# A change to a kernel

A Trainium2 kernel in raw Bass. Each change is traced through the code before it is run; then its result is given, and at the end why.

## The inputs

From the reference program:

~~~python
kernel_name = 'mk_gnn_resnorm_d4_gnn_r8_3c7a00'
~~~

The reference program's inputs, by name, type and shape:

~~~text
x: float32 [6250, 128]
src: int32 [100000]
dst: int32 [100000]
edge_attr_8: float32 [100000, 8]
edge_weight: float32 [100000]
L0_gnn_W1: float32 [128, 128]
L0_gnn_b1: float32 [128]
L0_gnn_W2: float32 [128, 128]
L0_gnn_b2: float32 [128]
L0_gnn_W3: float32 [128, 128]
L0_gnn_b3: float32 [128]
L0_gnn_Wl: float32 [128, 128]
L0_gnn_bl: float32 [128]
L1_gnn_W1_self: float32 [128, 128]
L1_gnn_W1_neigh: float32 [128, 128]
L1_gnn_b1: float32 [128]
L1_gnn_W2_self: float32 [128, 128]
L1_gnn_W2_neigh: float32 [128, 128]
L1_gnn_b2: float32 [128]
L2_gnn_enc_w1: float32 [128, 128]
L2_gnn_enc_b1: float32 [128]
L2_gnn_enc_w2: float32 [128, 128]
L2_gnn_enc_b2: float32 [128]
L2_gnn_conv_w: float32 [5, 128, 128]
L2_gnn_gru_wih: float32 [384, 128]
L2_gnn_gru_whh: float32 [384, 128]
L2_gnn_gru_bih: float32 [384]
L2_gnn_gru_bhh: float32 [384]
L2_gnn_dec_w1: float32 [128, 128]
L2_gnn_dec_b1: float32 [128]
L2_gnn_dec_w2: float32 [128, 128]
L2_gnn_dec_b2: float32 [128]
L3_gnn_W: float32 [128, 128]
L3_gnn_b: float32 [128]
~~~

## The kernel

This version passes the check below. Parts that the changes do not touch are left out, as marked.

~~~python
from collections import namedtuple
from contextlib import ExitStack, contextmanager
import concourse.bass as bass
from concourse import mybir
F32, BF16, F16 = mybir.dt.float32, mybir.dt.bfloat16, mybir.dt.float16
I32, U16 = mybir.dt.int32, mybir.dt.uint16
ALU, ACT, AX = mybir.AluOpType, mybir.ActivationFunctionType, mybir.AxisListType.X
ds = bass.ds
P = 128
D = 128
N = 6250
E = 100000
CHUNKS = -(-N // P)
NP = CHUNKS * P
TAIL = N - (CHUNKS - 1) * P
STEPS = 5
EPS = 1e-5
ARENA = 49088
TB = 16
B = P * TB
NB = -(-E // B)
TILES = NB * TB
EDGES = TILES * P
EQ_PAIR = (TB + 1) * P
EQ_FAR = TB * P
EQ_SLOT = EQ_FAR * (TB // 2 + 1)
DUMP = NP * NP
SPARE = 2 * P * TB
ZONES = 36
ZONE = 256
ZONE_COUNT = -(-NP // ZONE)
PER_BATCH = 16 * TB
AHEAD = 16
LAST_TILES = -(-(E - (NB - 1) * B) // P)
HALF_UP = (CHUNKS + 1) // 2
ORDER = [NB - 1] + [t - d for t in range(NB - 2, 8, -4) for d in (1, 3, 0, 2)] + [7, 5, 2, 4, 1, 6, 3, 0]
PAD_EDGES = EDGES - E
PAD_AT = B - PAD_EDGES
KEY_BIT = 0x50000000
DVE_ROWS = 6
BANK = 512
UC = 4
UNITS = -(-CHUNKS // UC)
PAD = UNITS * UC
BLOCKS = UNITS
SWEEPS = ((0, 4, 0), (4, 3, 4), (7, 3, 0), (10, 3, 4))
SPLIT = len(SWEEPS) - 1
DOWNWARD = ((9, 4, 0), (5, 4, 4), (1, 4, 0), (0, 1, 4))
LAST_BANKS = (7, 3)
OUT_LAG = 2
ENC_LAG = 2
HEAD_BANKS = (0, 1, 2, 3)
HEAD_TURNED = 7
HEAD_LAPS = 4
SLOT = 4 * BANK
LAP = 8
LAPS = (CHUNKS - 1) // LAP
USED0 = LAP
SAGE_STAGE = 4
DENSE_BANKS = ((0, 1), (4, 5), (5, 6), (5,))
SAGE_BANKS = (((0, 1, 2),), ((4, 5, 6),), ((5, 6, 7),), ((5, 6, 7),))
GROUP = 3
GROUPS = (CHUNKS - 1) // GROUP
EARLY_ORDER = tuple(range(5 * UC, CHUNKS)) + tuple(range(UC, 5 * UC)) + tuple(range(UC))
EARLY_SWEEPS = ((5, 4, 0), (9, 4, 4), (2, 3, 0), (0, 2, 4))
EARLY_LAPS = {"gcn": (4,), "sage": (5,)}
LN_SCALE = 1024.0
LN_BOUND = 11.5
WEIGHTS = ("W1", "W2", "W3T", "Wl", "W1s", "W1n", "W2s", "W2n", "E1T", "E2T", "D1T", "D2T", "L3W",
           "wihT0", "wihT1", "wihT2", "whhT0", "whhT1", "whhT2", "cT0", "cT1", "cT2", "cT3", "cT4")
ROWS = ("b1", "b2", "bl", "sb1", "sb2", "db2", "b4")
COLS = ("b3", "eb1", "eb2", "bi0", "bi1", "bi2", "bh0", "bh1", "bh2", "db1")
def block_width(b):
    return min(BANK, NP - b * BANK)
def walk(eng, lead, main, after):
    lead(0, 0)
    main(0, 0)
    with eng.Fori(0, (UNITS - 1) // 2) as i:
        for q in (1, 0):
            j = 2 * i + (2 - q)
            lead(j, q)
            after(2 * i + (1 - q), 1 - q)
            main(j, q)
    after(UNITS - 1, 0)
# ... lines 85 to 97 left out
def nothing(j, q):
    pass
class Count:
    def __init__(self, eng, sem):
        self.eng, self.sem, self.n, self.over = eng, sem, 0, None
    def mark(self, ins):
        ins.then_inc(self.sem, 1)
        self.n += 1
    def value(self, back=0):
        n = self.n - back
        return n if self.over is None else self.over[0] * self.over[1] + n
    def wait(self, back=0):
        self.eng.wait_ge(self.sem, self.value(back))
    @contextmanager
    def loop(self, start, end, per):
        base = self.n
        with self.eng.Fori(start, end) as i:
            self.over, self.n = (i, per), base - start * per
            yield i
            assert self.n == base - start * per + per, (self.n, base, per)
        self.over, self.n = None, base + (end - start) * per
# ... lines 119 to 138 left out
def build_adjacency(nc, io, sems, persist, take, at, psum, c_added):
# ... lines 140 to 166 left out
    V = take(P, [TILES, 4], BF16)
# ... lines 168 to 183 left out
    def row_start(j):
        return j * EQ_PAIR if j < TB // 2 else (TB - 1 - j) * EQ_PAIR + (j + 1) * P
    def block_of(j, i):
        at = row_start(j) + (i - j) * P
        return slice(at, at + P)
    def own_at(i):
        return i if i < TB // 2 else TB // 2 + TB - 1 - i
# ... lines 191 to 201 left out
        for table, of, zeroed, zone in ((W_rows, zero, w_zeroed, ZONE), (C_rows, z16, c_zeroed, BANK)):
# ... lines 203 to 223 left out
    def scalar(act):
        for to, of in ((row_ends[:, 0, :], io["src"]), (row_ends[:, 1, :], io["dst"])):
            act.dma_start(to, of.rearrange("(p t) -> p t", t=TILES)).then_inc(s["rows_in"], 16)
        for to, of in ((ends[:, 1, :], io["dst_t"]), (ends[:, 0, :], io["src_t"]), (w, io["ew_t"])):
            act.dma_start(to, of).then_inc(s["edges_in"], 16)
        act.wait_ge(s["key_set"], 1)
        act.dma_start(keys.rearrange("(p t) -> p t", t=TILES), row_key).then_inc(s["keys_out"], 16)
        act.wait_ge(s["keys_out"], 16)
        rows = keys.rearrange("(b e) -> b e", e=B)
        def load_keys(b):
            act.dma_start(krow[:, b % 2, :].bitcast(I32),
                          rows[b:b + 1, :].to_broadcast([P, B])).then_inc(row_in[b % 2], 16)
# ... lines 236 to 240 left out
        def distance(b, u):
            j, slot = DVE_ROWS + u, b % 2
            n = b * late + u
            if n >= 2:
                act.wait_ge(s["late_rows"], n - 1)
            act.activation(apart[:, u % 2, 0:(TB - j) * P], krow[:, slot, j * P:], ACT.Square,
                           bias=keyf[:, b * TB + j:b * TB + j + 1], scale=-1.0).then_inc(s["apart_set"], 1)
        def equality(b, u):
            j, slot = DVE_ROWS + u, b % 2
            at = row_start(j)
            act.wait_ge(s["apart_set"], b * late + u + 1)
            act.activation(Eq[:, slot, at:at + (TB - j) * P], apart[:, u % 2, 0:(TB - j) * P], ACT.Relu,
                           bias=one[:, 0:1], scale=-1.0,
                           accum_out=total[:, b % 3, j:j + 1]).then_inc(s["late_rows"], 1)
# ... lines 255 to 269 left out
    def gpsimd(pool):
# ... lines 271 to 281 left out
        for k, (first, n, _) in enumerate(DOWNWARD[:SPLIT]):
            pool.memset(limits[:, k:k + 1], float(first * BANK)).then_inc(s["ramps"], 1)
        pool.wait_ge(s["ramps"], 7 + SPLIT)
        pool.memset(ident, 1.0).then_inc(s["ident_set"], 1)
# ... lines 286 to 314 left out
        def link(ins):
            step.mark(ins)
            step.wait()
        dve.memset(zero, 0.0).then_inc(s["zero_set"], 1)
        dve.memset(persist["x_nm"][:, CHUNKS - 1:, :].rearrange("p a b -> p (a b)"), 0.0).then_inc(s["x_pad_set"], 1)
        def cells(to, of_src, of_dst, high, keep_high=None, keep_low=None):
            link(dve.tensor_scalar(to, of_src, float(CHUNKS), None, ALU.mult))
            link(dve.tensor_scalar(high, of_dst, 7, None, ALU.logical_shift_right))
            if keep_high is not None:
                dve.tensor_copy(keep_high, high)
            link(dve.tensor_tensor(to, to, high, ALU.add))
            link(dve.tensor_scalar(to, to, 7, None, ALU.logical_shift_left))
            link(dve.tensor_scalar(high, of_dst, P - 1, None, ALU.bitwise_and))
            if keep_low is not None:
                dve.tensor_copy(keep_low, high)
            link(dve.tensor_tensor(to, to, high, ALU.bitwise_or))
# ... lines 331 to 388 left out
        def compare_rows(b, slot):
            dve.wait_ge(row_in[slot], 16 * (b // 2 + 1))
            if b >= 2:
                dve.wait_ge(s["batch_counted"], b - 1)
            for j in range(DVE_ROWS):
                at = row_start(j)
                ins = dve.tensor_scalar(Eq[:, slot, at:at + (TB - j) * P], krow[:, slot, j * P:],
                                        keyf[:, b * TB + j:b * TB + j + 1], None, ALU.is_equal, ALU.add,
                                        accum_out=total[:, b % 3, j:j + 1])
            ins.then_inc(s["row_used"], 1)
# ... lines 399 to 483 left out
def waited(pool, tick, ticked, n):
    if n:
        pool.wait_ge(ticked, n)
    pool.tensor_tensor(tick[:, 1:2], tick[:, 0:1], tick[:, 0:1], ALU.add).then_inc(ticked, 1)
def tiles_of(b):
    return TB if b < NB - 1 else LAST_TILES
def adds_landed(parity):
    return AHEAD + 16 * sum(tiles_of(b) for b in range(parity, NB, 2))
def batch_before(pool, flight, flight_set, b):
    if b == 0:
        return None
    if b == 1:
        pool.wait_ge(flight_set, 1)
    return pool.value_load(flight[0:1, b - 1:b], min_val=AHEAD, max_val=PER_BATCH * (NB // 2 + 1))
def add_column(pool, table, idx, values, t, of=None):
    of = t if of is None else of
    return pool.indirect_dma_start(table, bass.IndirectOffsetOnAxis(idx[:, t:t + 1], 0), values[:, of:of + 1], None,
                                   compute_op=ALU.add)
def stage_list():
    stages = [("start", None, (True, None, True)), ("gcn", 0, (True, None, True)), ("gcn", 1, (True, None, True)),
              ("gcn", 2, (False, "ln", False)),
              ("sage", 0, (False, 0, False)),
              ("enc", 1, (False, 1, False))]
    stages += [("gru", n, (False, 1, False)) for n in range(STEPS - 1)]
    return stages + [("out", None, (False, "ln", True))]
def last_layer(stages):
    last = Bases()
    for stage in stages:
        last.advance(*stage)
    last.units = units_before(stages, len(stages))
    return last
LEADS = (("start", None), ("gcn", 2))
AFTERS = (("gcn", 0), ("sage", 0))
def sweeps_of(name, arg):
    return DOWNWARD if (name, arg) in LEADS else EARLY_SWEEPS if (name, arg) in AFTERS else SWEEPS
def early_units():
    return [j for sweep in range(len(DOWNWARD)) for j in range(DOWNWARD[sweep][0], sum(DOWNWARD[sweep][:2]))]
def early_units_of(sweep):
    first, n, _ = DOWNWARD[sweep]
    return range(first, first + n)
def sage_banks(j):
    sweep = next(i for i in range(len(DOWNWARD)) if j in early_units_of(i))
    return SAGE_BANKS[sweep][j % len(SAGE_BANKS[sweep])]
def early_parts(name):
    return [1 + laps * LAP for laps in EARLY_LAPS[name]]
def early_before(name, arg, sweep):
    if (name, arg) in LEADS and sweep == SPLIT:
        return sum(early_parts(AFTERS[LEADS.index((name, arg))][0]))
    return sum(early_parts(name)[sweep + 1:]) if (name, arg) in AFTERS else 0
def begun(name, arg, sweep):
    return (name, arg) in AFTERS and sweep < len(EARLY_LAPS[name])
def dense_bank(j):
    sweep = next(i for i in range(len(DOWNWARD)) if j in early_units_of(i))
    return DENSE_BANKS[sweep][j % len(DENSE_BANKS[sweep])]
def early_chunk(place):
    return EARLY_ORDER[place]
def headed(stages, k):
    return k < len(stages) and stages[k][0] in ("gru", "out")
def bases_before(stages, k):
    base = Bases()
    for stage in stages[:k]:
        base.advance(*stage)
    return base
def kept_before(stages, k):
    return 1 + UNITS * sum(((n, a) in (("gcn", 2), ("enc", 1)) or n == "gru") for n, a, _ in stages[:k])
def blocks_of(sweep):
    first, n, _ = SWEEPS[sweep]
    return range(first, first + n)
def chunks_of(j):
    return UC if j < UNITS - 1 else CHUNKS - UC * (UNITS - 1)
class Bases:
    def __init__(self):
        self.products = self.read = self.seconds = 1
        self.features = self.inputs = self.gates = self.norms = 0
        self.used, self.laps, self.firsts, self.selfs, self.sum_dve, self.sum_act, self.copied = USED0, 0, 0, 0, 0, 0, 0
    def advance(self, name, arg, feeds):
        has = lambda *names: UNITS if name in names else 0
        self.products += has("gcn", "sage", "enc", "gru", "out")
        self.seconds += has("sage", "enc") + (UNITS if (name, arg) in
                                                           [("gcn", 2)] + [("gru", n) for n in range(STEPS - 1)] else 0)
        self.features += UNITS if feeds else 0
        self.inputs += has("gcn", "enc") if (name, arg) not in AFTERS else 0
        self.gates += has("gru", "out")
        self.norms += UNITS if (name, arg) in (("gcn", 2), ("enc", 1)) or name == "out" else 0
        self.read += has("gcn", "sage", "enc", "gru", "out")
def run_layers(nc, io, sems, persist, take, at, psum, c_added):
# ... lines 570 to 623 left out
    landed = [sems(f"landed{i}") for i in range(LAP + 1)]
# ... lines 625 to 627 left out
    def unit(ap, j):
        return ap[:, ds(j * BANK, BANK)]
    def nodes(ap, j):
        return ap[:, ds(j * UC, UC), :]
    def region(k):
        return 1 if 0 < k < SAGE_STAGE else 0
    def sums_to(k):
        return side[1 - region(k)]
    def summed(k):
        return sums_to(k - 1) if k else None
    def parts_of(k):
        return halves[region(k)]
    def features_of(k):
        return side[region(k)].rearrange("p (c f) -> p c f", f=D)
    def half(parts, part, j):
        return parts[:, ds(j, 1), part, :].rearrange("p a x -> p (a x)")
    def out_nodes(n):
        return unit_out[:, n % 2]
    def bank_nm(b):
        return psum[:, b, :].rearrange("p (c f) -> p c f", f=D)
# ... lines 648 to 656 left out
        for k, (name, arg, feeds) in enumerate(stages):
# ... lines 658 to 660 left out
                def keep(j, q):
                    pool.wait_ge(s["unit_set"], j + (before + 1))
                    if bias is None:
                        ins = pool.tensor_copy(nodes(x_nm, j), unit_out[:, q])
                    else:
                        ins = pool.tensor_tensor(nodes(x_nm, j), unit_out[:, q],
                                                 bias.unsqueeze(1).to_broadcast([P, UC, D]), ALU.add)
                    ins.then_inc(s["kept"], 1)
                walk(pool, nothing, keep, nothing)
    def sync(sp):
        used, wide_before = USED0, True
        sp.wait_ge(built, 1)
        sp.wait_ge(ready_set, 1)
        for k, (name, arg, feeds) in enumerate(stages):
# ... lines 675 to 679 left out
            if wide_before and not wide:
                sp.wait_ge(s["chunk_used"], used)
            added = w_added if k == 0 else c_added if wide_before and not wide else None
            wide_before = wide
            for sweep, (first, n, _) in enumerate(sweeps_of(name, arg)):
                c0 = first * BANK
                width = min(n * BANK, NP - c0)
                def load(c, slot):
                    sp.dma_start(ring[:, slot, 0:width], table[ds(c * P, P), c0:c0 + width]) \
                        .then_inc(landed[slot], 16)
                rest = begun(name, arg, sweep)
                if used > CHUNKS and not rest:
                    sp.wait_ge(s["chunk_used"], used - CHUNKS + 1)
                if (name, arg) in LEADS and sweep == SPLIT:
                    after = AFTERS[LEADS.index((name, arg))]
                    for part, (block, blocks, _) in zip(early_parts(after[0]), sweeps_of(*after)):
                        for place in range(part):
                            slot = LAP if place == 0 else (place - 1) % LAP
                            if place:
                                sp.wait_ge(s["chunk_used"], used + place - LAP + 1)
                            if place == 2 and k == 0:
                                sp.wait_ge(landed[LAP], 16 * (sweep + 1))
                            if place > 2 and k == 0:
                                sp.wait_ge(landed[(place - 3) % LAP], 16 * (LAPS * SPLIT + (place - 3) // LAP + 1))
                            sp.dma_start(ring[:, slot, 0:blocks * BANK],
                                         table[ds(early_chunk(place) * P, P), block * BANK:(block + blocks) * BANK]) \
                                .then_inc(landed[slot], 16)
                        used += part
                        sp.wait_ge(s["chunk_used"], used - part + 1)
                if added:
                    least = [adds_landed(u) for u in range(2)]
                    if sweep < SPLIT:
                        least = [sp.value_load(ready[sweep:sweep + 1, u:u + 1], min_val=PER_BATCH, max_val=most)
                                 for u, most in enumerate(least)]
                    for u in range(2):
                        sp.wait_ge(added[u], least[u])
                if rest:
                    part = early_parts(name)[sweep]
                    for place in range(part, CHUNKS):
                        sp.wait_ge(s["chunk_used"], used + place - part + 1 - LAP + 1)
                        load(early_chunk(place), (place - 1) % LAP)
                    used += CHUNKS - part
                    continue
                load(0, LAP)
                if k == 0 and sweep < SPLIT:
                    laps = LAPS * sweep
                    for c in range(1, CHUNKS):
                        slot, lap = (c - 1) % LAP, laps + (c - 1) // LAP
                        sp.wait_ge(s["chunk_used"], used + c - LAP + 1)
                        if c == 2:
                            sp.wait_ge(landed[LAP], 16 * (sweep + 1))
                        if c > 2:
                            sp.wait_ge(landed[(c - 3) % LAP], 16 * (laps + (c - 3) // LAP + 1))
                        load(c, slot)
                    used += CHUNKS
                    continue
                if (name, arg) in LEADS and sweep == SPLIT:
                    for g in range(GROUPS):
                        sp.wait_ge(s["chunk_used"], used + (g - LAP + 2 if g < LAP else GROUP * (g - LAP + 1) + 1))
                        c = 1 + g * GROUP
                        sp.dma_start(ring[:, g % LAP, 0:GROUP * width].rearrange("p (k w) -> p k w", w=width),
                                     table[c * P:(c + GROUP) * P, c0:c0 + width].rearrange("(k p) w -> p k w", p=P)) \
                            .then_inc(landed[g % LAP], 16)
                    used += CHUNKS
                    continue
                with sp.Fori(0, LAPS) as i:
                    for u in range(LAP):
                        sp.wait_ge(s["chunk_used"], i * LAP + (used + u - LAP + 2))
                        load(i * LAP + (u + 1), u)
                used += CHUNKS
        sp.wait_ge(s["out_written"], 16 * UNITS)
    def tensor(pe):
        base = Bases()
# ... lines 753 to 755 left out
        pe.matmul(psum[:, 6, 0:D], wt["W3T"], wt["Wl"], start=True, stop=True).then_inc(s["seconds"], 1)
        pe.matmul(psum[:, 5, 0:D], b3wide, wt["Wl"], start=True, stop=True).then_inc(s["chunk_used"], USED0)
        for k, (name, arg, feeds) in enumerate(stages):
            fm, to, parts, h_nm = summed(k), sums_to(k), parts_of(k), features_of(k)
# ... lines 760 to 763 left out
            def wait_read(j, behind):
                if isinstance(j, int) and j < behind:
                    return
                pe.wait_ge(s["products_read"], j + (base.read + 1 - behind))
            def products(j, q):
# ... lines 769 to 782 left out
                elif name in ("gru", "out"):
# ... lines 784 to 787 left out
                    elif name == "gru" and not (isinstance(j, int) and j < 2):
                        pe.wait_ge(s["seconds_read"], j + (base.seconds - 1))
                    gate_products(j, (4, 5, 6))
                    if name == "gru" and isinstance(j, int) and j == 1:
                        pe.wait_ge(s["seconds_read"], base.seconds + 1)
                    last_gate(j, 7)
            def gate_products(j, banks):
                for gate in range(2):
                    pe.matmul(psum[:, banks[gate], :], gates[:, gate * D:(gate + 1) * D], unit(fm, j),
                              start=True, stop=False)
                    pe.matmul(psum[:, banks[gate], :], wt[f"whhT{gate}"], unit(h_fm, j), start=False,
                              stop=True).then_inc(s["probs_in"], 1)
                pe.matmul(psum[:, banks[2], :], wt["whhT2"], unit(h_fm, j), start=True, stop=True)
            def last_gate(j, bank):
                pe.matmul(psum[:, bank, :], gates[:, 2 * D:], unit(fm, j), start=True, stop=True) \
                    .then_inc(s["products"], 1)
            def seconds(j, q):
                def wait_second(behind):
                    if isinstance(j, int) and j < behind:
                        return
                    pe.wait_ge(s["seconds_read"], j + (base.seconds + 1 - behind))
                if (name, arg) == ("gcn", 2) or name == "enc":
                    bank = 6 + q
# ... lines 811 to 816 left out
                    pe.wait_ge(s["unit_set"], j + (base_units + 1))
                    if not (isinstance(j, int) and j == UNITS - 1):
                        pe.wait_ge(s["gates_set"], 2 * j + (2 * base.gates + 3))
                    else:
                        wait_second(1)
                    for c in range(UC):
                        ins = pe.transpose(psum[:, 4, c * P:(c + 1) * P],
                                           unit_out[:, q].rearrange("p c f -> p (c f)")[:, c * P:(c + 1) * P], ident)
                    ins.then_inc(s["seconds"], 1)
            def chunk(c, slot, sweep, arrivals, begin=False, unit_of=None, at_=None, of=None, offset=0):
                first, n, bank = sweeps_of(*(of or (name, arg)))[sweep]
                held, (u_, w_) = parts_of(SAGE_STAGE) if of else parts, at_ or divmod(c, UC)
                still = wide and (k == 0 and sweep > 0 or of is not None)
                pe.wait_ge(landed[slot], arrivals)
                if wide and not still:
                    pe.wait_ge(s["chunk_set"], c + (base.copied + 1))
                elif unit_of is not None:
                    pe.wait_ge(s["features_set"], unit_of)
                ring = ring32 if wide else ring16
                slot32 = LAP - 1 if slot == LAP else slot
                for part in range(1 if wide else 2):
                    for b in range(n):
                        width = block_width(first + b)
                        lhs = features_of(1 if of else 0)[:, c, :] if still else \
                            chunk32[:, slot32, :] if wide else half(held, part, u_)[:, w_ * P:(w_ + 1) * P]
                        ins = pe.matmul(psum[:, bank + b, 0:width], lhs, ring[:, slot, offset + b * BANK:offset + b * BANK + width],
                                        start=begin and part == 0, stop=False, skip_group_check=True)
                ins.then_inc(s["chunk_used"], 1)
            def dense(j, ahead):
                n = early_units().index(j)
                if n >= 2:
                    pe.wait_ge(s["products_read"], ahead.read + n - 1)
                for c in range(UC):
                    ins = pe.matmul(psum[:, dense_bank(j), c * D:(c + 1) * D],
                                    summed(1)[:, j * BANK + c * P:j * BANK + (c + 1) * P], wt["W1"], start=True, stop=True)
                ins.then_inc(s["products"], 1)
            def sage_products(j, ahead):
                n = early_units().index(j)
                pe.wait_ge(s["products_read"], ahead.read + n)
                near, own, _ = sage_banks(j)
                for c in range(UC):
                    sl, nodes_ = slice(c * D, (c + 1) * D), slice(j * BANK + c * P, j * BANK + (c + 1) * P)
                    pe.matmul(psum[:, own, sl], h_fm[:, nodes_], wt["W1s"], start=True, stop=True)
                    ins = pe.matmul(psum[:, near, sl], summed(SAGE_STAGE)[:, nodes_], wt["W1n"], start=True, stop=True)
                ins.then_inc(s["products"], 1)
            def sage_turned(j, ahead, before):
                n = early_units().index(j)
                pe.wait_ge(s["seconds_read"], ahead.seconds + n)
                pe.wait_ge(s["unit_set"], before + n + 1)
                for c in range(UC):
                    ins = pe.transpose(psum[:, sage_banks(j)[2], c * P:(c + 1) * P], out_nodes(n)[:, c, :], ident)
                ins.then_inc(s["seconds"], 1)
            def last_product(j):
                if j >= 2:
                    pe.wait_ge(s["products_read"], last.read + j - 1)
                for c in range(chunks_of(j)):
                    ins = pe.matmul(psum[:, LAST_BANKS[j % 2], c * D:(c + 1) * D],
                                    to[:, (j * UC + c) * P:(j * UC + c + 1) * P], wt["L3W"], start=True, stop=True)
                ins.then_inc(s["products"], 1)
            def own_features(sweep):
                first, n, bank = sweeps_of(name, arg)[sweep]
                for c in range(first * UC, min((first + n) * UC, CHUNKS)):
                    to = psum[:, bank + c // UC - first, c % UC * P:c % UC * P + P]
                    for part in range(1 if wide else 2):
                        lhs = h_nm[:, c, :] if wide else parts[:, c // UC, part, c % UC * P:c % UC * P + P]
                        ins = pe.matmul(to, lhs, ident if wide else ident16, start=False, stop=False,
                                        skip_group_check=True)
                ins.then_inc(s["selfs_added"], 1)
            wide, scale, selfs = feeds
            laps = base.laps
            feat = base.features
            def run(i, q, c0):
                for u in range(4):
                    c = c0 + u
                    need = (i * 2 + (q + (u == 3))) + (feat + 1)
                    chunk(c, 4 * q + u, 0, 16 * i + 16 * (laps + 1), False, need, (2 * i + (q + (u + 1) // UC), (u + 1) % UC))
            def early_spell(place, ahead, of, sweep=0, past=0):
                c = early_chunk(place)
                slot, lap = (LAP, base.firsts) if place == 0 else ((place - 1) % LAP, base.laps - past + (place - 1) // LAP)
                chunk(c, slot, sweep, 16 * (lap + 1), place == 0, ahead.features + early_units().index(c // UC) + 1,
                      of=of)
            def spell(c):
                if 0 <= c < CHUNKS:
                    slot, lap = (LAP, base.firsts) if c == 0 else ((c - 1) % LAP, laps + (c - 1) // LAP)
                    chunk(c, slot, 0, 16 * (lap + 1), c == 0, feat + c // UC + 1)
            def encoded(j, q):
                seconds(j, q)
                spell((j - 1) * UC - ENC_LAG + 1)
                pe.wait_ge(s["seconds_read"], j + (base.seconds + 1))
                pe.matmul(psum[:, 4 + q, :], wt["E1T"], unit(h_fm, j), start=True, stop=True) \
                    .then_inc(s["enc_in"], 1)
# ... lines 908 to 916 left out
            def decoded(j):
                pe.wait_ge(s["state_set"], j + 1)
                pe.wait_ge(s["gates_set"], 2 * base.gates + 2 * min(j + 2, UNITS))
                pe.matmul(psum[:, 5, :], wt["D1T"], unit(h_fm, j), start=True, stop=True).then_inc(s["dec_in"], 1)
                spell((j - OUT_LAG) * UC + 1)
                pe.wait_ge(s["dec_mid"], j + 1)
                for c in range(UC):
                    ins = pe.matmul(psum[:, 4, c * D:(c + 1) * D], own_in[:, j % 2, c * P:(c + 1) * P],
                                    wt["D2T"], start=True, stop=True)
                ins.then_inc(s["dec_out"], 1)
# ... lines 927 to 983 left out
            for sweep in range(len(SWEEPS)):
                if sweep:
                    if sweep == 1:
                        pe.wait_ge(s["features_set"], feat + UNITS)
                        if (name, arg) in (("gcn", 2), ("sage", 0)):
                            pe.wait_ge(s["seconds_read"], base.seconds + UNITS)
                    else:
                        pe.wait_ge(s["sum_dve"], base.sum_dve_before) if base.sum_dve_before else None
# ... lines 992 to 994 left out
                    if early and sweep == 2:
                        pe.wait_ge(s["products_read"], ahead.read + DOWNWARD[0][1])
                        pe.wait_ge(s["seconds_read"], ahead.seconds + DOWNWARD[0][1])
                    if early and sweep == SPLIT:
                        pe.wait_ge(s["sum_dve"], base.sum_dve)
                        pe.wait_ge(s["sum_act"], base.sum_act)
                        pe.wait_ge(s["products_read"], ahead.read + sum(n for _, n, _ in DOWNWARD[:2]))
                        pe.wait_ge(s["seconds_read"], ahead.seconds + sum(n for _, n, _ in DOWNWARD[:2]))
                        units = early_units_of(sweep - 1)
                        for i_, part in enumerate(early_parts("sage")):
                            for place in range(part):
                                u, rest = divmod(place, UC)
                                if i_ == 0 and not rest and 0 < u <= len(units):
                                    sage_turned(units[u - 1], ahead, before)
                                if i_ == 0 and not rest and u < len(units):
                                    sage_products(units[u], ahead)
                                early_spell(place, ahead, ("sage", 0), i_)
                            base.firsts, base.laps = base.firsts + 1, base.laps + part // LAP
                    if lead_in and sweep > 1:
                        pe.wait_ge(s["products_read"], ahead.read + sum(n for _, n, _ in DOWNWARD[:sweep - 1]))
                    if lead_in and sweep == SPLIT:
                        pe.wait_ge(s["sum_dve"], base.sum_dve)
# ... lines 1017 to 1021 left out
                            early_spell(place, ahead, AFTERS[0])
                        base.firsts, base.laps = base.firsts + 1, base.laps + part // LAP
                    laps = base.laps
                    if begun(name, arg, sweep):
                        for place in range(early_parts(name)[sweep], CHUNKS):
                            early_spell(place, base, (name, arg), sweep, EARLY_LAPS[name][sweep])
                    else:
                        chunk(0, LAP, sweep, 16 * (base.firsts + 1), True)
                    lap = LAPS if begun(name, arg, sweep) else 0
                    if (early or lead_in) and sweep == SPLIT:
                        for c in range(1, CHUNKS):
                            g, u = divmod(c - 1, GROUP)
                            chunk(c, g % LAP, sweep, 16 * (laps + g // LAP + 1), offset=u * BANK)
                        lap = LAPS
                    if lead_in and sweep < SPLIT:
                        units = early_units_of(sweep - 1)
                        for lap in range(LAPS):
                            for u in range(LAP):
                                chunk(lap * LAP + (u + 1), u, sweep, 16 * lap + 16 * (laps + 1))
                            if lap == 0:
                                pe.wait_ge(s["sum_dve"], base.sum_dve)
                            if lap < len(units):
                                dense(units[lap], ahead)
                        lap = LAPS
                    if early and sweep < SPLIT:
                        units = early_units_of(sweep - 1)
                        for j in (*units, None):
                            for u in range(LAP):
                                chunk(lap * LAP + (u + 1), u, sweep, 16 * lap + 16 * (laps + 1))
# ... lines 1051 to 1103 left out
                if selfs:
                    own_features(sweep)
                base.sum_dve_before, base.sum_act_before = base.sum_dve, base.sum_act
                n = sweeps_of(name, arg)[sweep][1]
                base.sum_dve += n if wide else n // 2
                base.sum_act += 0 if wide else (n + 1) // 2
                base.used += CHUNKS
                base.copied += CHUNKS if wide and (k == 0) == (sweep == 0) or k == 2 else 0
                base.firsts += 0 if begun(name, arg, sweep) else 1
                base.laps += GROUPS // LAP if (name, arg) in LEADS and sweep == SPLIT else LAPS - EARLY_LAPS[name][sweep] if begun(name, arg, sweep) else LAPS
            if name == "out":
                pe.wait_ge(s["sum_dve"], base.sum_dve)
                pe.wait_ge(s["sum_act"], base.sum_act)
                for j in blocks_of(SPLIT):
                    last_product(j)
            base.advance(name, arg, feeds)
    def scalar(act):
        base = Bases()
        out = io["out"]
        act.wait_ge(built, 1)
        act.wait_ge(loaded, 80)
        act.activation(first_kept, cols[:, 0:1], ACT.Copy).then_inc(s["kept"], 1)
        act.activation(tick[:, 5:6], cols[:, 0:1], ACT.Copy).then_inc(s["seconds_read"], 1)
        act.activation(tick[:, 6:7], cols[:, 0:1], ACT.Copy).then_inc(s["new_set"], 1)
        act.activation(b3wide, col["b3"].to_broadcast([P, D]), ACT.Copy).then_inc(s["b3_spread"], 1)
# ... lines 1129 to 1131 left out
        for k, (name, arg, feeds) in enumerate(stages):
# ... lines 1133 to 1159 left out
            def main(j, q):
                if name in ("gru", "out"):
                    act.wait_ge(s["products_read"], j + (base.read + 1))
                    act.activation(new_n, pre_n, ACT.Tanh, bias=col["bi2"]).then_inc(s["new_set"], 1)
                if name == "gru":
                    act.wait_ge(s["unit_set"], j + (base_units + 1))
                    act.activation(unit(h_fm, j), unit_out[:, q].rearrange("p c f -> p (c f)"), ACT.Copy) \
                        .then_inc(s["kept"], 1)
                if norm and name != "out":
                    root(j)
            def root(j, norms=None):
                act.wait_ge(s["var_set"], j + ((base.norms if norms is None else norms) + 1))
                act.activation(std, meanvar[:, :, 1], ACT.Sqrt, bias=eps).then_inc(s["std_set"], 1)
            def after(j, q):
# ... lines 1174 to 1176 left out
                if (name, arg) == ("gcn", 2) or name == "enc":
                    act.wait_ge(s["seconds"], j + (base.seconds + 1))
                    act.wait_ge(s["seconds_read"], j + base.seconds)
                    act.activation(tick[:, 7:8], cols[:, 0:1], ACT.Copy)
                    act.activation(unit(h_fm, j), psum[:, 6 + q, :], ACT.Copy) \
                        .then_inc(s["seconds_read"], 1)
                elif name == "gru":
                    act.wait_ge(s["seconds"], j + (base.seconds + 1))
                    act.activation(half(parts, 0, j), psum[:, 4, :], ACT.Copy,
                                   scale=up[:, 1:2]).then_inc(s["hi_set"], 1)
                if wide and name in ("start", "gcn"):
                    act.wait_ge(s["features_set"], j + (base.features + 1))
                    last = isinstance(j, int)
                    for c in ((0,) if last else range(UC)):
                        slot = (LAP - 1, 0, 1, 2)[c] if q == 0 else (3, 4, 5, 6)[c]
                        act.wait_ge(s["chunk_used"], j * UC + (base.used + c - LAP + 1))
                        at_ = ds(j * UC + c, 1)
                        act.activation(chunk32[:, slot, :], h_nm[:, at_, :].rearrange("p a f -> p (a f)"),
                                       ACT.Copy).then_inc(s["chunk_set"], 1)
            def sage_kept(j, ahead):
                act.wait_ge(s["seconds"], ahead.seconds + early_units().index(j) + 1)
                act.activation(unit(h_fm, j), psum[:, sage_banks(j)[2], :], ACT.Copy).then_inc(s["seconds_read"], 1)
            def head(ahead, following):
                for gate, (to, bias) in enumerate(((gate_r, br), (gate_z, bz))):
                    act.wait_ge(s["probs_in"], 2 * ahead.gates + gate + 1)
                    act.activation(to, psum[:, HEAD_BANKS[gate], :], ACT.Sigmoid, bias=bias).then_inc(s["gates_set"], 1)
                act.wait_ge(s["products_read"], ahead.read + 1)
                act.activation(new_n, pre_n, ACT.Tanh, bias=col["bi2"]).then_inc(s["new_set"], 1)
                if following == "gru":
                    act.wait_ge(s["unit_set"], units_before(stages, k + 1) + 1)
                    act.activation(unit(h_fm, 0), unit_out[:, 0].rearrange("p c f -> p (c f)"), ACT.Copy) \
                        .then_inc(s["kept"], 1)
            def last_unit(j):
                root(j, last.norms)
                act.wait_ge(s["unit_set"], last.units + j + 1)
                if j < UNITS - 1:
                    act.dma_start(out[j * BANK:(j + 1) * BANK, :].rearrange("(c p) f -> p c f", p=P),
                                  nodes(result, j)).then_inc(s["out_written"], 16)
                else:
                    act.dma_start(out[(CHUNKS - 1) * P:, :], result[0:TAIL, CHUNKS - 1, :]) \
                        .then_inc(s["out_written"], 16)
# ... lines 1218 to 1231 left out
            def decoded(j):
                act.wait_ge(s["dec_in"], j + 1)
                if j >= 2:
                    act.wait_ge(s["dec_out"], j - 1)
                act.activation(own_in[:, j % 2], psum[:, 5, :], ACT.Relu, bias=col["db1"]).then_inc(s["dec_mid"], 1)
                act.wait_ge(s["dec_read"], j + 1)
                act.activation(work, work, ACT.Sigmoid).then_inc(s["dec_set"], 1)
                root(j)
# ... lines 1240 to 1260 left out
            if feeds:
# ... lines 1262 to 1267 left out
                for sweep, (first, n, bank) in enumerate(sweeps_of(name, arg)):
                    if wide and sweep and k:
                        act.wait_ge(s["chunk_used"], base.used)
                        act.activation(chunk32[:, LAP - 1, :], h_nm[:, 0, :], ACT.Copy).then_inc(s["chunk_set"], 1)
                        with act.Fori(0, LAPS) as i:
                            for u in range(LAP):
                                act.wait_ge(s["chunk_used"], i * LAP + (base.used + u - LAP + 2))
                                act.activation(chunk32[:, u, :],
                                               h_nm[:, ds(i * LAP + (u + 1), 1), :].rearrange("p a f -> p (a f)"),
# ... lines 1277 to 1287 left out
                    if not wide:
                        act.wait_ge(s["chunk_used"], base.used + early_before(name, arg, sweep))
                        if feeds[2]:
                            act.wait_ge(s["selfs_added"], base.selfs)
# ... lines 1292 to 1301 left out
    def vector(dve):
        step = Count(dve, s["dve_step"])
        base = Bases()
        def link(ins):
            step.mark(ins)
            step.wait()
        def spread(ap):
            return ap.unsqueeze(2).to_broadcast([P, UC, D])
        def along(r):
            return r.unsqueeze(1).to_broadcast([P, UC, D])
# ... lines 1312 to 1333 left out
        link(dve.tensor_tensor(dinv_w[:, now], dinv_w[:, now], dmask[:, now], ALU.mult))
        dve.wait_ge(s["chunk_used"], USED0)
        dve.tensor_copy(W3l, psum[:, 4, 0:D]).then_inc(s["products_read"], 1)
        link(dve.tensor_tensor(row3l, psum[:, 5, 0:D], row["bl"], ALU.add))
        for k, (name, arg, feeds) in enumerate(stages):
            fm, to, parts, h_nm = summed(k), sums_to(k), parts_of(k), features_of(k)
            if name == "gru":
                dve.wait_ge(s["hi_set"], hi_before(stages, k) + 1)
                dve.scalar_tensor_tensor(out=half(parts, 1, 0), in0=psum[:, HEAD_TURNED, :], scalar=up[:, 1:2],
                                         in1=half(parts, 0, 0), op0=ALU.mult,
                                         op1=ALU.subtract).then_inc(s["seconds_read"], 1)
                dve.wait_ge(s["seconds_read"], base.seconds + 1)
                dve.tensor_copy(tick[:, 3:4], tick[:, 1:2]).then_inc(s["features_set"], 1)
            if k and (name, arg) not in AFTERS:
# ... lines 1348 to 1368 left out
            def last_unit(j):
                dve.wait_ge(s["products"], last.products + j + 1)
                ps = bank_nm(LAST_BANKS[j % 2])
                for c in range(chunks_of(j)):
                    ins = dve.scalar_tensor_tensor(out=work[:, c, :], in0=ps[:, c, :],
                                                   scalar=dinv_c[:, j * UC + c:j * UC + c + 1],
                                                   in1=x_nm[:, j * UC + c, :], op0=ALU.mult, op1=ALU.add)
                ins.then_inc(s["products_read"], 1)
                dve.wait_ge(s["products_read"], last.read + j + 1)
                norm_at[0] = last.norms + j + 1
                normalise(lambda c: result[:, j * UC + c, :], chunks_of(j))
                dve.wait_ge(s["unit_set"], last.units + j + 1)
            def two_parts(of, j, scale=LN_SCALE, done=None, held=None):
                hi, lo = (half(held or parts, p_, j).rearrange("p (c f) -> p c f", f=D) for p_ in range(2))
                link(dve.tensor_scalar(hi, of, scale, None, ALU.mult))
                dve.scalar_tensor_tensor(out=lo, in0=of, scalar=scale, in1=hi, op0=ALU.mult,
                                         op1=ALU.subtract).then_inc(s["features_set"], 1)
                dve.wait_ge(s["features_set"], j + (base.features + 1) if done is None else done)
# ... lines 1387 to 1415 left out
            def out_free(j, seconds_of=True, kept_of=True):
                if isinstance(j, int) and j < 2:
                    return
                if seconds_of:
                    dve.wait_ge(s["seconds"], j + (base.seconds - 1))
                if kept_of:
                    dve.wait_ge(s["kept"], j + (kept - 1))
# ... lines 1423 to 1486 left out
            def after(j, q):
# ... lines 1488 to 1493 left out
                elif name == "gru":
                    dve.wait_ge(s["hi_set"], j + (hi_before(stages, k) + 1))
                    dve.scalar_tensor_tensor(out=half(parts, 1, j), in0=psum[:, 4, :],
                                             scalar=up[:, 1:2], in1=half(parts, 0, j),
                                             op0=ALU.mult, op1=ALU.subtract).then_inc(s["seconds_read"], 1)
                    dve.wait_ge(s["seconds_read"], j + (base.seconds + 1))
                    dve.tensor_copy(tick[:, 3:4], tick[:, 1:2]).then_inc(s["features_set"], 1)
                elif name == "out":
# ... lines 1502 to 1561 left out
            if feeds:
                for sweep, (first, n, bank) in enumerate(sweeps_of(name, arg)):
# ... lines 1564 to 1600 left out
                    base.selfs += feeds[2]
                    dve.wait_ge(s["chunk_used"], base.used + early_before(name, arg, sweep))
                    if feeds[2]:
                        dve.wait_ge(s["selfs_added"], base.selfs)
# ... lines 1605 to 1620 left out
NEXT_GRU = {("enc", 1): 0} | {("gru", n): n + 1 for n in range(STEPS - 1)}
def units_before(stages, k):
    return UNITS * sum((n, a) == ("gcn", 2) or n in ("sage", "enc", "gru", "out") for n, a, _ in stages[:k])
def new_before(stages, k):
    return 1 + UNITS * sum(n in ("gru", "out") for n, _, _ in stages[:k])
def hi_before(stages, k):
    return UNITS * sum(n in ("enc", "gru") for n, _, _ in stages[:k])
def marks_per_unit(name, arg):
    if name == "gcn":
        return 3 if arg == 2 else 0
    return {"start": 0, "sage": 2, "enc": 3,
            "gru": 3, "out": 0}[name]
def gnn_kernel(nc, io):
    with ExitStack() as ctx:
        arena = ctx.enter_context(nc.sbuf_tensor("arena", [P, ARENA], F32))
        psum = ctx.enter_context(nc.psum_tensor("psum", [P, 8, BANK], F32))
        def sems(name):
            return ctx.enter_context(nc.semaphore(name))
# ... lines 1639 to 1657 left out
        block = nc.Block()
        with block:
            @block.sync
            def _(sp):
                build.sync(sp)
                layers.sync(sp)
            @block.scalar
            def _(act):
                build.scalar(act)
                layers.scalar(act)
            @block.gpsimd
            def _(pool):
                build.gpsimd(pool)
                layers.gpsimd(pool)
            @block.vector
            def _(dve):
                build.vector(dve)
                layers.vector(dve)
            @block.tensor
            def _(pe):
                build.tensor(pe)
                layers.tensor(pe)
def kernel(**inputs):
# ... lines 1681 to 1684 left out
    def padded(v, fill):
        v = np.concatenate([v[:PAD_AT], np.full(PAD_EDGES, fill, v.dtype), v[PAD_AT:]]).reshape(NB, B)
        return v[ORDER].reshape(EDGES)
    def by_tile(v):
        return np.ascontiguousarray(v.reshape(TILES, P).T)
# ... lines 1690 to 1710 left out
    io = {n: nc.dram_tensor(f"in_{n}", v.shape, mybir.dt.from_np(v.dtype), kind="ExternalInput").ap()
          for n, v in arrays.items()}
    io["out"] = nc.dram_tensor("out", (N, D), F32, kind="ExternalOutput").ap()
    io["W_adj"] = nc.dram_tensor("W_adj", (DUMP + SPARE, 1), F32, kind="Internal").ap()
    io["C_adj"] = nc.dram_tensor("C_adj", (DUMP + SPARE, 1), F16, kind="Internal").ap()
    io["keys"] = nc.dram_tensor("keys", (EDGES,), I32, kind="Internal").ap()
# ... lines 1717 to 1720 left out
~~~

## The check

Each version is built for the chip and then run in the instruction-level simulator with its race detector on. The run must end, and the outputs must be finite and agree with the reference within bounds. A version can fail by a data race, a semaphore race, a deadlock, NaN or inf, wrong values, a read of memory that it has not written, or a refusal by the build. The simulator fills memory that was never written with NaN and refuses most reads of bytes that still belong to an earlier tile. The race detector takes semaphore waits and drains, with what follows from them, as order. Queue order serves between TensorE's matmuls and transposes, except in the row-tile case below; on another engine it does not order a compute instruction's write after an earlier compute instruction's read, whatever the distance. It also counts as data races, when nothing orders them, two engines on one PSUM bank and 32-partition quadrant, reads included; two matmuls from different row tiles of one tiling mode into one bank and quadrant; and two Pool instructions in which different Q7 cores both read or both write the same 16 partitions, the cores being counted from each operand's start partition. A wait on an engine's compute instruction covers its earlier compute instructions. Most reads of SBUF or PSUM bytes last written under another tensor's name are refused, padding included.

## Change 1, to the kernel above

~~~diff
--- before.py
+++ after.py
@@ -58,12 +58,10 @@
 USED0 = LAP
 SAGE_STAGE = 4
 DENSE_BANKS = ((0, 1), (4, 5), (5, 6), (5,))
-SAGE_BANKS = (((0, 1, 2),), ((4, 5, 6),), ((5, 6, 7),), ((5, 6, 7),))
-GROUP = 3
-GROUPS = (CHUNKS - 1) // GROUP
+SAGE_BANKS = (((0, 1, 2),), ((4, 5, 6),), ((5, 6, 7),), ((4, 5, 4),))
 EARLY_ORDER = tuple(range(5 * UC, CHUNKS)) + tuple(range(UC, 5 * UC)) + tuple(range(UC))
-EARLY_SWEEPS = ((5, 4, 0), (9, 4, 4), (2, 3, 0), (0, 2, 4))
-EARLY_LAPS = {"gcn": (4,), "sage": (5,)}
+EARLY_SWEEPS = {"gcn": ((5, 4, 0), (9, 4, 4), (2, 3, 0), (0, 2, 4)), "sage": ((9, 4, 0), (7, 2, 6), (3, 4, 0), (0, 3, 4))}
+EARLY_LAPS = {"gcn": (4,), "sage": (5, 5)}
 LN_SCALE = 1024.0
 LN_BOUND = 11.5
 WEIGHTS = ("W1", "W2", "W3T", "Wl", "W1s", "W1n", "W2s", "W2n", "E1T", "E2T", "D1T", "D2T", "L3W",
@@ -515,7 +513,7 @@
 LEADS = (("start", None), ("gcn", 2))
 AFTERS = (("gcn", 0), ("sage", 0))
 def sweeps_of(name, arg):
-    return DOWNWARD if (name, arg) in LEADS else EARLY_SWEEPS if (name, arg) in AFTERS else SWEEPS
+    return DOWNWARD if (name, arg) in LEADS else EARLY_SWEEPS[name] if (name, arg) in AFTERS else SWEEPS
 def early_units():
     return [j for sweep in range(len(DOWNWARD)) for j in range(DOWNWARD[sweep][0], sum(DOWNWARD[sweep][:2]))]
 def early_units_of(sweep):
@@ -701,8 +699,8 @@
                                 sp.wait_ge(landed[LAP], 16 * (sweep + 1))
                             if place > 2 and k == 0:
                                 sp.wait_ge(landed[(place - 3) % LAP], 16 * (LAPS * SPLIT + (place - 3) // LAP + 1))
-                            sp.dma_start(ring[:, slot, 0:blocks * BANK],
-                                         table[ds(early_chunk(place) * P, P), block * BANK:(block + blocks) * BANK]) \
+                            sp.dma_start(ring[:, slot, 0:min(blocks * BANK, NP - block * BANK)],
+                                         table[ds(early_chunk(place) * P, P), block * BANK:min((block + blocks) * BANK, NP)]) \
                                 .then_inc(landed[slot], 16)
                         used += part
                         sp.wait_ge(s["chunk_used"], used - part + 1)
@@ -731,15 +729,6 @@
                         if c > 2:
                             sp.wait_ge(landed[(c - 3) % LAP], 16 * (laps + (c - 3) // LAP + 1))
                         load(c, slot)
-                    used += CHUNKS
-                    continue
-                if (name, arg) in LEADS and sweep == SPLIT:
-                    for g in range(GROUPS):
-                        sp.wait_ge(s["chunk_used"], used + (g - LAP + 2 if g < LAP else GROUP * (g - LAP + 1) + 1))
-                        c = 1 + g * GROUP
-                        sp.dma_start(ring[:, g % LAP, 0:GROUP * width].rearrange("p (k w) -> p k w", w=width),
-                                     table[c * P:(c + GROUP) * P, c0:c0 + width].rearrange("(k p) w -> p k w", p=P)) \
-                            .then_inc(landed[g % LAP], 16)
                     used += CHUNKS
                     continue
                 with sp.Fori(0, LAPS) as i:
@@ -823,7 +812,7 @@
                         ins = pe.transpose(psum[:, 4, c * P:(c + 1) * P],
                                            unit_out[:, q].rearrange("p c f -> p (c f)")[:, c * P:(c + 1) * P], ident)
                     ins.then_inc(s["seconds"], 1)
-            def chunk(c, slot, sweep, arrivals, begin=False, unit_of=None, at_=None, of=None, offset=0):
+            def chunk(c, slot, sweep, arrivals, begin=False, unit_of=None, at_=None, of=None):
                 first, n, bank = sweeps_of(*(of or (name, arg)))[sweep]
                 held, (u_, w_) = parts_of(SAGE_STAGE) if of else parts, at_ or divmod(c, UC)
                 still = wide and (k == 0 and sweep > 0 or of is not None)
@@ -839,7 +828,7 @@
                         width = block_width(first + b)
                         lhs = features_of(1 if of else 0)[:, c, :] if still else \
                             chunk32[:, slot32, :] if wide else half(held, part, u_)[:, w_ * P:(w_ + 1) * P]
-                        ins = pe.matmul(psum[:, bank + b, 0:width], lhs, ring[:, slot, offset + b * BANK:offset + b * BANK + width],
+                        ins = pe.matmul(psum[:, bank + b, 0:width], lhs, ring[:, slot, b * BANK:b * BANK + width],
                                         start=begin and part == 0, stop=False, skip_group_check=True)
                 ins.then_inc(s["chunk_used"], 1)
             def dense(j, ahead):
@@ -1002,6 +991,8 @@
                         pe.wait_ge(s["seconds_read"], ahead.seconds + sum(n for _, n, _ in DOWNWARD[:2]))
                         units = early_units_of(sweep - 1)
                         for i_, part in enumerate(early_parts("sage")):
+                            if i_:
+                                pe.wait_ge(s["seconds_read"], ahead.seconds + early_units().index(units[-1]) + 1)
                             for place in range(part):
                                 u, rest = divmod(place, UC)
                                 if i_ == 0 and not rest and 0 < u <= len(units):
@@ -1028,17 +1019,12 @@
                     else:
                         chunk(0, LAP, sweep, 16 * (base.firsts + 1), True)
                     lap = LAPS if begun(name, arg, sweep) else 0
-                    if (early or lead_in) and sweep == SPLIT:
-                        for c in range(1, CHUNKS):
-                            g, u = divmod(c - 1, GROUP)
-                            chunk(c, g % LAP, sweep, 16 * (laps + g // LAP + 1), offset=u * BANK)
-                        lap = LAPS
-                    if lead_in and sweep < SPLIT:
-                        units = early_units_of(sweep - 1)
+                    if lead_in:
+                        units = early_units_of(sweep - 1) if sweep < SPLIT else ()
                         for lap in range(LAPS):
                             for u in range(LAP):
                                 chunk(lap * LAP + (u + 1), u, sweep, 16 * lap + 16 * (laps + 1))
-                            if lap == 0:
+                            if lap == 0 and units:
                                 pe.wait_ge(s["sum_dve"], base.sum_dve)
                             if lap < len(units):
                                 dense(units[lap], ahead)
@@ -1110,7 +1096,7 @@
                 base.used += CHUNKS
                 base.copied += CHUNKS if wide and (k == 0) == (sweep == 0) or k == 2 else 0
                 base.firsts += 0 if begun(name, arg, sweep) else 1
-                base.laps += GROUPS // LAP if (name, arg) in LEADS and sweep == SPLIT else LAPS - EARLY_LAPS[name][sweep] if begun(name, arg, sweep) else LAPS
+                base.laps += LAPS - EARLY_LAPS[name][sweep] if begun(name, arg, sweep) else LAPS
             if name == "out":
                 pe.wait_ge(s["sum_dve"], base.sum_dve)
                 pe.wait_ge(s["sum_act"], base.sum_act)
~~~

### Trace

**Step 1, the hunks.**
- Constants: unit 0's `SAGE_BANKS` become (4,5,4). `GROUP`/`GROUPS` go. Sage gets sweeps (9,4,0),(7,2,6),(3,4,0),(0,3,4), and `EARLY_LAPS["sage"]` is (5,5).
- `sweeps_of`: `EARLY_SWEEPS` is indexed by name.
- sync, early loads: ring width and table columns are clipped at NP.
- sync, last lead sweep: the grouped load is removed, so the plain `Fori` serves.
- `chunk`: `offset` is removed in the signature and in the matmul's ring operand.
- tensor, early sage parts: a `seconds_read` wait comes before the second part.
- tensor: the grouped chunk loop is removed, and `if lead_in:` now covers the last sweep.
- `base.laps`: the last lead sweep now adds LAPS.

**Step 2, coverage and shapes.** CHUNKS = 49, NP = 6272, UNITS = 13, LAPS = 6. The sage blocks are 9-12, 7-8, 3-6 and 0-2, so all 13 appear once. Each part has 1 + 5·8 = 41 places. The first part's columns run 4608 to min(6656, 6272), a width of 1664. The matmul for block 12 has width 128 and reads ring columns 1536:1664, exactly the loaded end. The second part loads 3584:4608, width 1024, for banks 6 and 7. The rest of sweep 0 uses `width = min(n * BANK, NP - c0)` = 1664. Nothing unwritten is read.

**Step 3, ring reuse during the early parts.** Can part 2 overwrite slot 8 too soon? After part 1, `used += part` is followed by a wait for `used - part + 1`, which is place 0 consumed. Part 2, place 1 uses slot 0 and waits for the new used − 6, or 35 uses of part 1. Slot 0's last reader was place 33, the 34th use. Place 8 uses slot 7 and waits for used + 1; its last reader was place 40, the 41st use. Both are covered.

**Step 4, the lead's last sweep.** Let Y be the count at its start. `load(0, LAP)` follows the wait on part 2's place 0. The loop waits for `i * LAP + (used + u - LAP + 2)`:
- i=0, u=0: Y−6. Slot 0's last early reader was the 34th of 41, which is Y−7.
- i=3, u=2: chunk 27 waits for Y+20, so chunk 19, slot 2's last reader, is done.
- i=5, u=7: chunk 48 waits for Y+41, so chunk 40 is done.

Each slot receives six loads. The tensor side waits for `16 * lap + 16 * (laps + 1)` with lap 0..5, and `base.laps` then gains 6. The old 2 belonged to 16 grouped loads over 8 slots, so the books agree. For ("start", None), units is `()`, so no `dense` is issued and the `sum_dve` wait is skipped; a `sum_dve` wait already stands before the early part.

**Step 5, gcn 2's last sweep.** Its grouped branch also served `early`. Who issues chunks 1..48 now? `lap` is 0, and the `early and sweep < SPLIT` branch does not apply. The code after it is left out (lines 1051 to 1103). Sage's sweeps 2 and 3 already have neither a lead nor a begun branch and need an ordinary loop there, so the printed lines point to one but do not show its condition.

**Step 6, landed counts across the stage edge.** Each early part adds `base.laps` 5 and `base.firsts` 1, so both parts add 10 and 2. The lead's last sweep adds 6 and 1. In sage sweep 0, place 41 uses slot 0 and lap `base.laps - 5 + 5`, the next load. The sweep adds 6 − 5 = 1, and sweep 1 repeats this. On sync, sweep 0's place 41 waits for Y+43, while slot 0's last reader (chunk 41) is use Y+42. Sweep 1's place 41 waits for Y+51 against Y+50. Sweep 2's slot 8 waits for Y+17 against Y+1. All are covered.

**Step 7, counts for the evacuating engines.** Let X be `base.used` after gcn 2. The two parts put 82 extra uses before its last sweep, and `early_before` gives 41 + 41 = 82 there. Sage sweep 0 truly ends at X+82+8 = X+90, and the wait is X+49+41 = X+90. Sweep 1 ends at X+98, waited as X+98+0. Sweep 2 ends at X+147, waited as X+147. No early read follows from these.

**Step 8, opening banks 6 and 7.** Units 1-4 use banks (5,6,7). Part 1 issues products at places 0, 4, 8, 12 and turns at 4, 8, 12, 16. `sage_turned(4)` waits `unit_set`; the body producing it is left out, but the unit depends on products from banks 5 and 6. Bank 7 is read by `sage_kept`, which increments `seconds_read`. Unit 4 has index 11 in `early_units()`, so the new wait is `ahead.seconds + 12`, exactly that read. It is not short by one, because the base starts at 1 along with the initial increment. The matmuls with `begin` therefore meet no reader of bank 7.

**Step 9, can that wait hang?** The transpose for unit 4 is already issued in part 1, and sync continues because tensor consumed part 1. ScalarE must reach `sage_kept(4)` before waiting for the last sweep's chunks. Its call site is left out, so this order cannot be settled. Part 1's late chunks also need unit 1-3 features from VectorE, which is already the old requirement.

**Step 10, unit 0 in banks 4, 5, 4.** Banks 0-3, 6 and 7 now hold open groups. The old triple (5,6,7) would have cleared written-bits in 6 and 7; the Trainium skill's PSUM page says a first matmul clears its whole bank over the quadrants written. Bank 4 held block 0, whose sum is the `summed(SAGE_STAGE)` input to this product, so the data order also implies bank 4 was read; the printed `sage_products` has only `products_read`, and its call site is left out. The near product and the later transpose share bank 4, but the transpose waits `unit_set` for that same unit. Both near and own matmuls have start and stop, so no partial sum spans their alternation. Nothing open is cleared.

**Step 11, later sage sweeps.** Sweep 1 waits `seconds_read` for all 13 units. Sweep 2 reuses banks 0-3 after `sum_dve_before`, the sweep 0 total; the matching `sum_act` line falls in a gap. Sweep 3 uses 4, 5 and 6 after the sweep 1 sums have freed 6 and 7. Sums per sweep are 2+2, 1+1, 2+2 and 1+2, following `n // 2` and `(n + 1) // 2`. Enc then starts where banks 0-3 and 4-6 were last used; the ordinary `SWEEPS` also end in 4-6, and its entry waits are left out.

**Step 12, weighing.** Ring slots, arrivals and use counts all balance. The riskiest access is the early opening of banks 6 and 7, closed by the added `seconds_read` wait together with unit 0's move to (4,5,4). What remains open is unprinted: the ordinary chunk loop and where ScalarE runs `sage_kept`. A pass is forecast, with a hang or bank race the residual risk.

Verdict before the run: it passes the check (chance of passing: 80 in 100).

### Result

The version passed the check.

## Why change 1 passed

A near version failed with a data race:

~~~text
PsumBankConflict: PSUM bank conflict (core 0): PE WRITE(psum) and the earlier Activation READ(psum) both use PSUM bank 7, partitions 0-31, and nothing orders them: the earlier instruction is Activation instruction #1539 and engine PE is only synchronized with Activation instructions through #1538.
Prior Instruction I-9025 : ACT Activation wait:S[l_seconds]>=26 out=[dt.float32@arena_set+24416:[[49088, 128], [1, 512]]] in=[dt.float32@psum_set+3584:[[4096, 128], [1, 512]], 0, 1, 0] func=ActivationFunctionType.Copy  update:S[l_seconds_read]++1
[cut]
~~~

From that version to this one:

~~~diff
--- before.py
+++ after.py
@@ -992,4 +992,6 @@
                         units = early_units_of(sweep - 1)
                         for i_, part in enumerate(early_parts("sage")):
+                            if i_:
+                                pe.wait_ge(s["seconds_read"], ahead.seconds + early_units().index(units[-1]) + 1)
                             for place in range(part):
                                 u, rest = divmod(place, UC)
~~~

The place most easily broken is the start of the second early sage part. Sweep `(7, 2, 6)` puts blocks 7 and 8 in banks 6 and 7, while units 1 to 4 used `(5, 6, 7)` during part one, with the turned copy in bank 7.

The near version lacked only the `if i_:` wait. Its message names a PE write against an Activation read at offset 3584, which is 7·512, bank 7. That read waits for 26. After gcn 2, `ahead.seconds` is 1 + 13 = 14, and unit 4 has index 11 in `early_units()`. So `sage_kept(4)` waits 14 + 11 + 1 = 26.

PE was ordered only through #1538. The likely cover is `sage_turned(4)`, whose `ahead.seconds + n` is 25, the copy of the unit before. Its `unit_set` wait does not cover the copy made after its own transpose.

The added wait asks `seconds_read` for 26, the count which `sage_kept(4)` raises, so the read has finished before bank 7 is opened.

The rule, two engines on one bank and quadrant need an order, comes from the message and the PSUM skill page, which calls it a real hardware error. The near version was not run on a chip.

The trace in hindsight. The forecast was right. Step 8 decided it: it found the reader in bank 7 and matched `ahead.seconds + 12` to it, and the message's 26 confirms the count with `ahead.seconds` at 14. The recounts of 41 places, Y+43 against Y+42, X+90 and X+98 hold. Steps 5, 9, 10 and 11 leaned on left-out lines, and step 8 inferred the `unit_set` producer. The pass settles, for the simulator, that step 5's loop issues the chunks, that step 9's wait does not hang, and that the unseen orders of steps 10 and 11 are sufficient.

When an accumulation is begun earlier in PSUM banks that other work still borrows, find the last reader of each bank and check that the opening matmul is ordered after that reader, for example by a wait on its own increment or on that of a later compute instruction of its engine; for bank 7 here, the last transpose's waits cover, of the copies, only those before its own.
